# A change to a kernel

A Trainium2 kernel in raw Bass. Each change is traced through the code before it is run; then its result is given, and at the end why.

## The inputs

From the reference program:

~~~python
kernel_name = 'mk_seq_preln_d1_jaxref_r8_e315f4'
~~~

The reference program's inputs, by name, type and shape:

~~~text
L0_attn_x: float32 [1, 2048, 128]
L0_attn_W_in: float32 [576, 128]
L0_attn_dw_weight: float32 [256, 4]
L0_attn_dw_bias: float32 [256]
L0_attn_W_bc: float32 [4096, 256]
L0_attn_W_out: float32 [128, 256]
L0_attn_skip: float32 [256]
L0_attn_A_log: float32 [32, 32]
L0_attn_dt_bias: float32 [32]
L0_ffn_W1: float32 [512, 128]
L0_ffn_b1: float32 [512]
L0_ffn_W2: float32 [128, 512]
L0_ffn_b2: float32 [128]
L0_ffn_scale: float32 []
~~~

## The kernel

This version passes the check below. Parts that the changes do not touch are left out, as marked.

~~~python
from contextlib import ExitStack
import numpy as np
import concourse.bass as bass
from concourse import mybir
F32 = mybir.dt.float32
BF16 = mybir.dt.bfloat16
ALU = mybir.AluOpType
ACT = mybir.ActivationFunctionType
P = 128
T = 2048
DM = 128
DI = 256
NH = 32
NS = 32
DH = DI // NH
KC = 4
FF = 512
L = 32
M = L // 2
TB = 256
NB = T // TB
CH = TB // L
G = NH // 4
GC = G * CH
HG = GC // 2
HU = HG * L
HALO = (KC - 1) * CH
TT = T // P
NQ = 4
U = G * TB
LN_EPS = 1e-5
NORM_EPS = 1e-8
DT_MIN, DT_MAX, K_MAX = 1e-4, 0.1, 0.5
FG = 4
FT = T // FG
def mixer_kernel(nc, a):
    with ExitStack() as ctx:
        def sb(name, shape, dt=F32):
            return ctx.enter_context(nc.sbuf_tensor(name, shape, dt))
        def sem(name):
            return ctx.enter_context(nc.semaphore(name))
# ... lines 42 to 55 left out
        one = sb("one", [P, 1])
# ... lines 57 to 68 left out
        rt = sb("rt", [P, TB])
        rt_hi = sb("rt_hi", [P, TB], BF16)
        rt_mid = sb("rt_mid", [P, TB], BF16)
        rt3 = sb("rt3", [3 * NH, 2, 2, TB], BF16)
        pd = sb("pd", [P, L + 1, GC])
        pi = sb("pi", [P, L + 1, GC])
        AB = sb("AB", [P, 2, L + 1, GC])
# ... lines 76 to 78 left out
        ZS = sb("ZS", [P, 2, 2, L + 1, GC])
        Z, S = ZS[:, 0], ZS[:, 1]
        to_end = sb("to_end", [P, 2, 2, G, CH + 1])
        across = sb("across", [P, 2, 2, G, CH])
        part = sb("part", [P, 2, 2, G, CH])
        E = sb("E", [P, 2, 2, HU])
        C = sb("C", [P, 2, 2, HU])
# ... lines 86 to 90 left out
        V = sb("V", [P, 2, TB])
        GS = sb("GS", [P, 2, TB])
        YG = sb("YG", [P, 2, TB])
        SV = sb("SV", [P, 2, TB])
# ... lines 95 to 97 left out
        VT = E[:, 1, 1, HU // 2:].rearrange("p (a c l) -> p a c l", a=2, l=L)
# ... lines 99 to 101 left out
        EF = [raw_flat[:, 1 - comp].rearrange("p (a l) -> p a l", l=L) for comp in range(2)]
        ET = E[:, :, :, :].rearrange("p k h (a l) -> p k (h a) l", l=L)
        GM = [E[:, 0, gh].rearrange("p (a l) -> p a l", l=L) for gh in range(2)]
        C_rows = C[:, :, :, :].rearrange("p k h (g c l) -> p k (h g) c l", l=L, c=CH)
        T0, T1 = (AB[:, 0].rearrange("p l a -> p (l a)")[:, HU * i:HU * i + HU] for i in range(2))
        VD = E[:, 1, 1, 0:HU // 2]
        def over_time(x):
            return x.rearrange("p (g l c) -> p g l c", l=L, c=CH)
        def by_chunk_rows(x):
            return x.rearrange("p (g c l) -> p g l c", l=L, c=CH)
        def steps(x, gh, first):
            return x[:, first:first + L, HG * gh:HG * gh + HG].rearrange("p l (g c) -> p g l c", c=CH)
# ... lines 114 to 132 left out
        ps = ctx.enter_context(nc.psum_tensor("ps", [P, 8, 512], F32))
        psf = ps[:, :, :].rearrange("p b c -> p (b c)")
        def slot(gh):
            return psf[:, 1024 * gh:1024 * gh + 1024]
# ... lines 137 to 161 left out
        begun = sem("begun")
        coef_used = sem("coef_used")
        rec_m = sem("rec_m")
        rec_a = sem("rec_a")
        val_mm = sem("val_mm")
        gate_ready = sem("gate_ready")
        v_ready = sem("v_ready")
        vt_ready = sem("vt_ready")
        w_mm = sem("w_mm")
        sq_ready = sem("sq_ready")
        raw_ready = sem("raw_ready")
        nrm_mm = sem("nrm_mm")
        root = sem("root")
        rt_step = sem("rt_step")
        rt3_ready = sem("rt3_ready")
        sv_ready = sem("sv_ready")
        dtv_mm = sem("dtv_mm")
        dtv_used = sem("dtv_used")
        r_mm = sem("r_mm")
        ec = sem("ec")
        ec_pool = sem("ec_pool")
        et_ready = sem("et_ready")
        psi_ready = sem("psi_ready")
        ub_zero = sem("ub_zero")
        ub_ready = sem("ub_ready")
        g_mm = sem("g_mm")
        gm_ready = sem("gm_ready")
        k_mm = sem("k_mm")
        kraw_ready = sem("kraw_ready")
        kin_ready = sem("kin_ready")
        st_step = sem("st_step")
# ... lines 193 to 202 left out
        turned2 = sem("turned2")
        copied2 = sem("copied2")
        outer = sem("outer")
        ffn_ready = sem("ffn_ready")
        biased = sem("biased")
        h_mm = sem("h_mm")
        h_ready = sem("h_ready")
        o_mm = sem("o_mm")
        o_step = sem("o_step")
        stored = sem("stored")
        REC = 2 * 2 * M
        EH = 14
        EC = 2 * EH
        EP = 8
        OPERAND = (0, 1, 3, 2)
        RT = 14
        UNITS = ((2, 0), (3, 0), (2, 1), (3, 1), (0, 0), (1, 0), (0, 1), (1, 1))
        LAST_USE = (7, 8, 3, 4)
        FREE = (None, None, 4, 7, 11, 14, EH + 4, EH + 7)
        PRO_XN = 2 * TT + 2 + 1
        PRO_EXP = 2 * TT + 2 + TT + 4 + 3
        PRO_PAR = PRO_EXP + 14
        PRO_SPLIT = PRO_PAR + 8
        PRO_ACT = 1 + 4 + 4 + 4
        EARLY = TT - 2
        LN_A = 3 * EARLY + 2
        def two_ways(tile, after, before, r):
            which, at = after
            v = tile[:, which, :, at, r] if len(tile.shape) == 5 else tile[:, which, at, r]
            w = tile[:, before[0], :, before[1], r] if len(tile.shape) == 5 else tile[:, before[0], before[1], r]
            dims = [list(d) for d in v.ap]
            return bass.AP(v.tensor, v.offset, [dims[0], [w.offset - v.offset, 2]] + dims[1:])
# ... lines 235 to 237 left out
        NHEAD = len(head) + 6
        NREST = len(rest)
        @block.sync
        def _(sp):
# ... lines 242 to 254 left out
            def weights(b, gh):
                for q in (2, 3, 0, 1):
                    if not isinstance(b, int) or b or gh:
                        sp.wait_ge(w_mm, 16 * b + 8 * gh - 8 + LAST_USE[q])
                    sp.dma_start(w_ring[:, q, :], a["w_bc"][4 * gh + q]).then_inc(w_slot[q], 16)
# ... lines 260 to 271 left out
            def residual_rows(b):
                sp.wait_ge(x1_ready, b + 1)
                sp.dma_start(xt[:, :, :], xtiles[b]).then_inc(xt_loaded, 16)
            def steps_of(b):
                sp.wait_ge(d_mm, 2 * b)
                sp.dma_start(x4[:, :], x4_blocks[b]).then_inc(x4_ready, 16)
                sp.wait_ge(x4_stored, 64)
                sp.wait_ge(dtv_mm, b)
                sp.dma_start(x4b[:, :], x4b_blocks[b]).then_inc(x4b_ready, 16)
# ... lines 281 to 306 left out
        def _(pe):
            def value(b):
                pe.wait_ge(raw_ready, 16 * b)
                for half in range(2):
                    for tap in range(KC):
                        mm = pe.matmul(ps[:, 7, TB * half:TB * half + TB], w_conv[:, tap, P * half:P * half + P],
                                       xn_flat[:, CH * tap:][:, bass.ds(b * (HALO + TB), TB)],
                                       start=(tap == 0), stop=(tap == KC - 1))
                mm.then_inc(val_mm, 1)
            def gate(b):
                pe.wait_ge(raw_ready, 16 * b + 16)
                for half in range(2):
                    col = DI + P * half
                    mm = pe.matmul(ps[:, 6, TB * half:TB * half + TB], w_in[:, col:col + P],
                                   xn_flat[:, HALO:][:, bass.ds(b * (HALO + TB), TB)], start=True, stop=True)
                mm.then_inc(gate_mm, 1)
            def d_rows(b, gh):
                if gh == 1:
                    pe.wait_ge(x4_ready, 16 * b + 16)
                    pe.wait_ge(gate_ready, b)
                    pe.wait_ge(v_ready, 2 * b + 2)
                else:
                    pe.wait_ge(d_out, 2 * b + 1)
                for g4 in range(4):
                    g = 4 * gh + g4
                    mm = pe.matmul(ps[:, 6 + g4 // 2, TB * (g4 % 2):TB * (g4 % 2) + TB],
                                   coef[:, P * g:P * g + P], x4[:, :], start=True, stop=True)
                mm.then_inc(d_mm, 1)
            def dt_rows(b):
                pe.wait_ge(x4b_ready, 16 * b + 48)
                pe.wait_ge(ec, EC * b)
                for gh in range(2):
                    for g4 in range(4):
                        g = 4 * gh + g4
                        mm = pe.matmul(slot(gh)[:, TB * g4:TB * g4 + TB], sel3[:, P * g:P * g + P], x4b[:, :],
                                       start=True, stop=True)
                    mm.then_inc(dt_mm, 1)
            def dt_inner(b):
                pe.wait_ge(coef_used, 10 * b + 10)
                for half in range(2):
                    mm = pe.matmul(ps[:, 3, TB * half:TB * half + TB], sel_in[:, P * half:P * half + P], x4b[:, :],
                                   start=True, stop=True)
                mm.then_inc(dtv_mm, 1)
            def product(b, gh, u):
# ... lines 351 to 355 left out
                if pair == 0:
                    pe.wait_ge(w_slot[q], 32 * b + 16 * gh + 16)
                if u >= 2 or gh == 1:
                    pe.wait_ge(raw_ready, 16 * b + 8 * gh + u - 1)
                weights = w_ring[:, q].rearrange("p (h c) -> p h c", h=2)
# ... lines 361 to 365 left out
                mm.then_inc(w_mm, 1)
            def sums(b, gh, m):
                if m == 0:
                    if gh == 0:
                        pe.wait_ge(x1_ready, b)
                    else:
                        pe.wait_ge(root, 2 * b + 1)
                pe.wait_ge(sq_ready, 16 * b + 8 * gh + 2 * m + 2)
                for i in range(2):
                    for u in (2 * m, 2 * m + 1):
                        q, pair = UNITS[u]
                        col = 28 - 16 * (q // 2) - 8 * pair - 4 * i
                        mm = pe.matmul(ps[32 * (q % 2):32 * (q % 2) + 32, 4, 0:TB], band[:, col:col + 32],
                                       sq[:, u % 3, TB * i:TB * i + TB], start=(m == 0 and i == 0),
                                       stop=(m == 3 and i == 1))
                mm.then_inc(nrm_mm, 1)
            def scale(b, k):
                gh, q = k // 4, OPERAND[k % 4]
                if k % 4 == 0:
                    pe.wait_ge(rt3_ready, 8 * b + 4 * gh + 4)
                    pe.wait_ge(rt_step, RT * b + 7 * gh + 7)
                if k == 0:
                    pe.wait_ge(coef_used, 10 * b + 10)
                elif k == 1:
                    pe.wait_ge(ub_ready, 4 * b + 4)
                    pe.wait_ge(dtv_used, b + 1)
                else:
                    pe.wait_ge(ec, EC * b + FREE[k])
                for g4 in range(4):
                    col = NS * (16 * (q // 2) + 4 * g4)
                    mm = pe.matmul(slot(k % 2)[:, TB * g4:TB * g4 + TB], sel3[:, col:col + P], rt3[:, gh, q % 2, :],
                                   start=True, stop=True)
                mm.then_inc(r_mm, 1)
            def own_values(b):
                pe.wait_ge(vt_ready, b + 1)
                for gh in range(2):
                    for r in range(4):
                        for j in range(4):
                            g4 = (j + r) % 4
                            col = CH * DH * (4 * gh + g4)
                            mm = pe.matmul(ps[32 * j:32 * j + 32, 2, col:col + CH * DH],
                                           ident[:, 32 * g4:32 * g4 + 32], VT[:, gh, :, DH * j:DH * j + DH],
                                           start=True, stop=True)
                mm.then_inc(ub_mm, 1)
# ... lines 410 to 424 left out
            def inputs_moved(b, gh):
                pe.wait_ge(kraw_ready, 2 * b + gh + 1)
                by_group = ps[:, 5, :].rearrange("p (a g d) -> p a g d", g=4, d=DH)
                for r in range(4):
                    for j in range(4):
                        g4 = (j + r) % 4
                        mm = pe.matmul(by_group[32 * j:32 * j + 32, :, g4, :], ident[:, 32 * g4:32 * g4 + 32],
                                       kraw[:, :, DH * j:DH * j + DH], start=True, stop=True)
                mm.then_inc(kin_mm, 1)
            def scores(b, gh, part):
                if part == 0:
                    pe.wait_ge(ec, EC * b + EH * gh + EH)
                    pe.wait_ge(ec_pool, EP * b + 4 * gh + 4)
                    pe.wait_ge(kin_ready, 2 * b + gh + 1)
# ... lines 439 to 452 left out
            def out_rows(g, c):
                return ps[32 * (g % 4):32 * (g % 4) + 32, 5, (g // 4) * TB + c * L:(g // 4) * TB + c * L + L]
            def outputs_local(b):
                pe.wait_ge(gm_ready, 3 * b + 3)
                for c in range(CH):
                    for g in range(G):
                        gc = g * CH + c
                        mm = pe.matmul(out_rows(g, c), ub[:, gc, :], GM[gc // HG][:, gc % HG, :], start=(c == 0 and g < 4), stop=False)
                mm.then_inc(local_mm, 1)
            def outputs_state(b, first):
                pe.wait_ge(vb_ready, 8 * b + first + 5)
                for c in range(first, first + 4):
                    for g in range(G):
                        pe.matmul(out_rows(g, c), vb[:, c % 4, 0, g, :], C_rows[:, 0, g, c, :], start=False, stop=False)
                        mm = pe.matmul(out_rows(g, c), vb[:, c % 4, 1, g, :], C_rows[:, 1, g, c, :], start=False,
                                       stop=(c == CH - 1 and g >= 4))
                    mm.then_inc(y_mm, 1)
            def projection(b):
                pe.wait_ge(root, 2 * b + 4 if not isinstance(b, int) or b + 1 < NB else 2 * NB)
                pe.wait_ge(yg_step, 2 * b + 2)
                for i in range(2):
                    for half in range(2):
                        mm = pe.matmul(ps[:, 4, DM * i:DM * i + DM], YG[:, half, P * i:P * i + P], w_out[:, half, :],
                                       start=(half == 0), stop=(half == 1))
                mm.then_inc(out_mm, 1)
# ... lines 478 to 567 left out
            def turn_tiles(i0, i1):
                for i in range(i0, i1):
                    pe.wait_ge(ln2, (2 * EARLY + 3 + i) if i < EARLY else (LN_A + 7 + i - EARLY))
                    pe.transpose(psf[:, DM * i:DM * i + DM], xn2[:, i, :], ident[:, :]).then_inc(turned2, 1)
            def outer_products():
                pe.wait_ge(lt_moved, 16)
                pe.wait_ge(copied2, 2)
                def token(t):
                    return lt[0:1, (t - 1) * DM:t * DM]
                for r in range(4):
                    pe.matmul(ps[:, 0, DM * r:DM * r + DM], token(2 + 2 * r), token(1 + 2 * r), start=True, stop=True)
                for r in range(4):
                    out = ps[:, 1, :].rearrange("p (q o) -> p q o", q=4)[:, :, 32 * r:32 * r + 32]
                    mm = pe.matmul(out, token(10 + 2 * r), token(9 + 2 * r).rearrange("o (k q) -> o q k", q=4),
                                   start=True, stop=True)
                mm.then_inc(outer, 1)
# ... lines 584 to 612 left out
            def hidden(f):
                for hb in range(4):
                    pe.wait_ge(copied2, f + 1)
                    pe.wait_ge(ffn_ready, 2)
                    k = 4 * f + hb
                    if k >= 2:
                        pe.wait_ge(h_ready, k - 1)
                    pe.matmul(ps[:, 6 + k % 2, :], w1[:, P * hb:P * hb + P], xn2T[:, FT * f:FT * f + FT],
                              start=True, stop=True).then_inc(h_mm, 1)
            def back(f):
                pe.wait_ge(h_ready, 4 * f + 4)
                if f == 0:
                    pe.wait_ge(x1_ready, NB + 1)
                if f >= 2:
                    pe.wait_ge(o_step, 2 * f - 3)
                for i in range(4):
                    for hb in range(4):
                        mm = pe.matmul(ps[:, 4 + f % 2, DM * i:DM * i + DM], hT[:, f % 2, hb, P * i:P * i + P],
                                       w2[:, hb, :], start=(hb == 0), stop=(hb == 3))
                mm.then_inc(o_mm, 1)
# ... lines 633 to 640 left out
        def _(act):
            def d_copies(b):
                for i, gh in enumerate((1, 0)):
                    act.wait_ge(d_mm, 2 * b + i + 1)
                    if i == 0:
                        act.wait_ge(rec_a, REC * b)
                    act.activation(d_rows_of[:, HG * gh:HG * gh + HG, 1:].rearrange("p (g c) l -> p g l c", c=CH),
                                   over_time(psf[:, 3072:4096]), ACT.Copy).then_inc(d_out, 1)
            def products_turned(b):
                act.wait_ge(pd_ready, b + 1)
                if not isinstance(b, int) or b:
                    act.wait_ge(ec, EC * b - EH + 2)
                act.activation(pd[:, :, :], d_rows_of.rearrange("p a l -> p l a"), ACT.Copy).then_inc(pd_turned, 1)
                act.wait_ge(pd_turned, b + 1)
                act.activation(d_rows_of, d_rows_of, ACT.Ln).then_inc(ln_ready, 1)
            def inverse_products(b):
                act.wait_ge(ln_ready, b + 1)
                if not isinstance(b, int) or b:
                    act.wait_ge(ec, EC * b - EH + 12)
                    act.wait_ge(psi_ready, 10 * b)
                act.activation(pi[:, :, :].rearrange("p l a -> p a l"), d_rows_of, ACT.Exp,
                               scale=-1.0).then_inc(pi_ready, 1)
            def value(b):
                act.wait_ge(val_mm, b + 1)
                if not isinstance(b, int) or b:
                    act.wait_ge(dtv_used, b)
                    act.wait_ge(sv_ready, 2 * b)
                for half in range(2):
                    act.activation(V[:, half, :], ps[:, 7, TB * half:TB * half + TB], ACT.Silu,
                                   bias=conv_b[:, half:half + 1]).then_inc(v_ready, 1)
            def gate(b):
                act.wait_ge(gate_mm, b + 1)
                act.wait_ge(yg_step, 2 * b)
                act.activation(by_chunk_rows(GS[:, :, :].rearrange("p h t -> p (h t)")), over_time(ps[:, 6, :]),
                               ACT.Silu).then_inc(gate_ready, 1)
            def skipped(b):
                act.wait_ge(v_ready, 2 * b + 2)
                if not isinstance(b, int) or b:
                    act.wait_ge(yg_step, 2 * b - 1)
                for half in range(2):
                    act.activation(SV[:, half, :].rearrange("p (c l) -> p l c", l=L),
                                   V[:, half, :].rearrange("p (l c) -> p l c", c=CH), ACT.Copy,
                                   scale=skip[:, half:half + 1]).then_inc(sv_ready, 1)
            def rows_out(b, gh, u0, u1):
                for u in range(u0, u1):
                    q, pair = UNITS[u]
                    act.wait_ge(w_mm, 16 * b + 8 * gh + u + 1)
                    if u >= 3:
                        act.wait_ge(nrm_mm, 8 * b + 4 * gh + (u - 3) // 2 + 1)
                    elif u == 0 and (not isinstance(b, int) or b or gh):
                        act.wait_ge(nrm_mm, 8 * b + 4 * gh)
                    act.activation(sq[:, u % 3, :], ps[:, 6 + u % 2, :], ACT.Square).then_inc(sq_ready, 1)
                    if not isinstance(b, int) or b:
                        if u == 0:
                            act.wait_ge(ec_pool, EP * b - EP + 4 * gh + 4)
                        elif u == 4:
                            act.wait_ge(g_mm, 3 * b - 1 + gh)
                    act.activation(raw[:, q, gh, 512 * pair:512 * pair + 512], ps[:, 6 + u % 2, :],
                                   ACT.Copy).then_inc(raw_ready, 1)
            def roots(b, part):
                act.wait_ge(nrm_mm, 8 * b + 4 * part + 4)
                if not isinstance(b, int) or b or part:
                    act.wait_ge(rt_step, RT * b + 7 * part)
                act.activation(rt[0:64, :], ps[0:64, 4, 0:TB], ACT.Sqrt).then_inc(root, 1)
            def split_scales(b, part):
                if not isinstance(b, int) or b:
                    act.wait_ge(r_mm, 8 * b + 4 * part - 4)
                for i, src in enumerate((rt_hi, rt_mid)):
                    act.wait_ge(rt_step, RT * b + 7 * part + 3 + 2 * i)
                    for k in range(2):
                        act.activation(rt3[NH * i:NH * i + NH, part, k, :], src[NH * k:NH * k + NH, :],
                                       ACT.Copy).then_inc(rt3_ready, 1)
            def own_values(b):
                act.wait_ge(ub_mm, b + 1)
                if not isinstance(b, int) or b:
                    act.wait_ge(local_mm, b)
                for j in range(4):
                    rows = slice(32 * j, 32 * j + 32)
                    act.activation(ub[rows, :, DH * j:DH * j + DH], ps[rows, 2, :].rearrange("p (a d) -> p a d", d=DH),
                                   ACT.Copy).then_inc(ub_ready, 1)
            def chunk_inputs(b, gh):
                act.wait_ge(k_mm, 2 * b + gh + 1)
                act.wait_ge(kin_mm, 2 * b + gh)
                act.activation(kraw[:, :, :], ps[:, 5, :].rearrange("p (a m) -> p a m", m=4 * DH),
                               ACT.Copy).then_inc(kraw_ready, 1)
            def inputs_moved(b, gh):
                act.wait_ge(kin_mm, 2 * b + gh + 1)
                act.wait_ge(st_ready, 18 * b + 1)
                act.activation(kin[:, :, :, 4 * gh:4 * gh + 4, :].rearrange("p c k g d -> p c k (g d)"),
                               ps[:, 5, :].rearrange("p (c k m) -> p c k m", c=CH, k=2), ACT.Copy).then_inc(kin_ready, 1)
            def spread_states(b, c):
                act.wait_ge(st_ready, 18 * b + 2 * c + 9)
                if c or not isinstance(b, int) or b:
                    act.wait_ge(y_mm, 8 * b + c)
                for j in range(4):
                    rows = slice(32 * j, 32 * j + 32)
                    act.activation(vb[rows, :, :, :, DH * j:DH * j + DH].rearrange("p c k g d -> p (c k g) d"),
                                   hist[rows, c:c + 4].rearrange("p c k g d -> p (c k g) d"),
                                   ACT.Copy).then_inc(vb_ready, 1)
            def first_half(b, before):
# ... lines 741 to 753 left out
                own_values(b)
                split_scales(b, 0)
                roots(b, 1)
            def second_half(b, after):
                skipped(b)
                gate(b)
                if after:
                    value(b + 1)
                    d_copies(b + 1)
                split_scales(b, 1)
                chunk_inputs(b, 0)
                inputs_moved(b, 0)
                if after:
                    next_block(b + 1)
            def next_block(b):
                rows_out(b, 0, 0, 3)
                products_turned(b)
                rows_out(b, 0, 3, 6)
                inverse_products(b)
                rows_out(b, 0, 6, 8)
                roots(b, 0)
# ... lines 775 to 805 left out
            act.wait_ge(ln2, 2 * EARLY + 1)
            act.activation(ln_rstd[:, 0:EARLY], ln_mv[:, 0:EARLY, 1], ACT.Sqrt).then_inc(root2, 1)
            spread_states(NB - 1, 0)
            spread_states(NB - 1, 4)
            act.wait_ge(ln2, LN_A + 5)
            act.activation(ln_rstd[:, EARLY:], ln_mv[:, EARLY:, 1], ACT.Sqrt).then_inc(root2, 1)
            for k in range(4 * FG):
                f, hb = k // 4, k % 4
                act.wait_ge(h_mm, k + 1)
                if hb == 0 and f >= 2:
                    act.wait_ge(o_mm, f - 1)
                act.activation(hT[:, f % 2, hb, :], ps[:, 6 + k % 2, :], ACT.Gelu,
                               bias=b1[:, hb:hb + 1]).then_inc(h_ready, 1)
        @block.gpsimd
        def _(pool):
            def sums(b, gh):
                ec_of, own = EC * b + EH * gh, EP * b + 4 * gh
                pool.wait_ge(ec, ec_of + 6)
                pool.tensor_tensor(by_chunk_rows(raw[:, 0, gh]), over_time(T0), over_time(E[:, 1, gh]),
                                   ALU.subtract).then_inc(ec_pool, 1)
                pool.wait_ge(ec, ec_of + 7)
                pool.tensor_tensor(by_chunk_rows(raw[:, 1, gh]), over_time(E[:, 0, gh]), over_time(T1),
                                   ALU.subtract).then_inc(ec_pool, 1)
                pool.wait_ge(y_mm, 8 * b)
                for comp, part in enumerate((T0, T1)):
                    pool.wait_ge(ec, ec_of + 13 + comp)
                    pool.tensor_tensor(by_chunk_rows(C[:, comp, gh]), over_time(part), over_time(raw[:, 3 - comp, gh]),
                                       ALU.add).then_inc(ec_pool, 1)
            def states(b):
                pool.wait_ge(st_ready, 18 * b + 1)
                pool.wait_ge(psi_ready, 10 * b + 10)
                for i in range(2):
                    m = across[:, i, :, :, 0].unsqueeze(3).broadcast_to([P, 2, G, DH])
                    pool.tensor_tensor(part[:, i], carry[:, :], m, ALU.mult).then_inc(st_step, 1)
                for i, src in enumerate((part[:, 0], part[:, 1])):
                    pool.wait_ge(st_step, 26 * b + 1 + i)
                    pool.tensor_tensor(st[0][:, i], src[:, 0], src[:, 1], ALU.add).then_inc(st_ready, 1)
                pool.wait_ge(kin_ready, 2 * b + 2)
                for c in range(CH):
                    pool.wait_ge(st_ready, 18 * b + 2 * c + 3)
                    pool.tensor_tensor(st_t[:, :], st[c][:, :], kin[:, c], ALU.add).then_inc(st_step, 1)
                    pool.wait_ge(st_step, 26 * b + 3 * c + 3)
                    for i, dst in enumerate((st_z, st_s)):
                        step = across[:, i, :, :, c + 1] if c + 1 < CH else to_end[:, i, :, :, CH]
                        m = step.unsqueeze(3).broadcast_to([P, 2, G, DH])
                        pool.tensor_tensor(dst[:, :], st_t[:, :], m, ALU.mult).then_inc(st_step, 1)
                    for i, src in enumerate((st_z, st_s)):
                        pool.wait_ge(st_step, 26 * b + 3 * c + 4 + i)
                        pool.tensor_tensor(st[c + 1][:, i], src[:, 0], src[:, 1], ALU.add).then_inc(st_ready, 1)
            def links(b):
                pool.wait_ge(rec_a, REC * b + REC)
                pool.wait_ge(pi_ready, b + 1)
                pool.wait_ge(newton, 2 * b + 2)
                last = pi[:, L].rearrange("p (g c) -> p g c", c=CH).unsqueeze(1).broadcast_to([P, 2, G, CH])
                by_chunk = "p k (g c) -> p k g c"
                w_end, s_end, w_0, s_0 = (q[:, :, at].rearrange(by_chunk, c=CH) for at in (L, 0) for q in (Z, S))
                pool.tensor_tensor(to_end[:, 0, :, :, 1:], w_end, last, ALU.mult).then_inc(psi_ready, 1)
                pool.tensor_copy(to_end[:, 1, :, :, 1:], s_end).then_inc(psi_ready, 1)
                pool.wait_ge(psi_ready, 10 * b + 2)
                for i, (start, comp) in enumerate(((s_0, 1), (w_0, 1))):
                    m = start[:, comp].unsqueeze(1).broadcast_to([P, 2, G, CH])
                    pool.tensor_tensor(part[:, i], m, to_end[:, i, :, :, 0:CH], ALU.mult).then_inc(psi_ready, 1)
                pool.wait_ge(psi_ready, 10 * b + 4)
                pool.tensor_tensor(across[:, 0], part[:, 0], part[:, 1], ALU.subtract).then_inc(psi_ready, 1)
                pool.wait_ge(psi_ready, 10 * b + 5)
                for i, (start, comp) in enumerate(((s_0, 0), (w_0, 0))):
                    m = start[:, comp].unsqueeze(1).broadcast_to([P, 2, G, CH])
                    pool.tensor_tensor(part[:, i], m, to_end[:, i, :, :, 0:CH], ALU.mult).then_inc(psi_ready, 1)
                pool.wait_ge(psi_ready, 10 * b + 7)
                pool.tensor_tensor(across[:, 1], part[:, 1], part[:, 0], ALU.subtract).then_inc(psi_ready, 3)
            pool.memset(ub[:, :, :], 0.0).then_inc(ub_zero, 1)
            pool.memset(d_rows_of[:, :, 0], 0.0).then_inc(zeroed, 1)
# ... lines 878 to 880 left out
            pool.wait_ge(head_loaded, 16 * NHEAD)
            pool.tensor_tensor(w_conv[:, :, :], w_conv[:, :, :], w_in[:, 0:DI].unsqueeze(1).broadcast_to([P, KC, DI]), ALU.mult).then_inc(zeroed, 1)
            pool.memset(carry[:, :], 0.0).then_inc(st_ready, 1)
            pool.memset(vb[:, :], 0.0).then_inc(vb_ready, 1)
            for q in range(2):
                for comp in range(2):
                    pool.memset(ZS[:, q, comp, M], 1.0 if q == comp else 0.0).then_inc(zeroed, 1)
            for i in range(2):
                for k in range(2):
                    pool.memset(to_end[:, i, k, :, 0:1], 1.0 if i == k else 0.0).then_inc(zeroed, 1)
            pool.memset(one[:, :], 1.0).then_inc(zeroed, 1)
            pool.wait_ge(pro_act, 1 + 4)
            pool.tensor_copy(halo[:, :, :, 1:], ends[:, :, :, 0:CH - 1]).then_inc(zeroed, 1)
            pool.tensor_copy(halo[:, 1:, :, 0], ends[:, 0:NB - 1, :, CH - 1]).then_inc(zeroed, 1)
            pool.wait_ge(zeroed, 14)
            pool.wait_ge(pro_act, PRO_ACT)
            def operand_sums(b):
                links(b)
                sums(b, 0)
                sums(b, 1)
            operand_sums(0)
            with pool.Fori(1, NB) as b:
                states(b - 1)
                operand_sums(b)
            states(NB - 1)
        @block.vector
        def _(dve):
            def running_products(b):
                dve.wait_ge(d_out, 2 * b + 2)
                if not isinstance(b, int) or b:
                    dve.wait_ge(zero_col, b)
                flat = d_rows_of.rearrange("p a l -> p (a l)")
                dve.tensor_tensor_scan(flat, flat, one[:, 0:1].broadcast_to([P, GC * (L + 1)]), 1.0, ALU.mult, ALU.max
                                       ).then_inc(pd_ready, 1)
            def coefficients(b):
                dve.wait_ge(pd_turned, b + 1)
                dve.wait_ge(ec_pool, EP * b)
                for g in range(G):
                    r = slice(CH * g, CH * g + CH)
                    if g % 4 == 0:
                        dve.wait_ge(dt_mm, 2 * b + 1 + g // 4)
                    dve.scalar_tensor_tensor(out=alpha[:, :, r], in0=over_time(slot(g // 4))[:, g % 4],
                                             scalar=a_ch[:, g:g + 1], in1=pd[:, 0:L, r], op0=ALU.mult,
                                             op1=ALU.mult).then_inc(coef_used, 1)
                dve.wait_ge(pi_ready, b + 1)
                dve.tensor_tensor(bt[:, 1:], pd[:, 1:], pi[:, 1:], ALU.mult).then_inc(newton, 1)
                dve.wait_ge(newton, 2 * b + 1)
                dve.scalar_tensor_tensor(out=pi[:, 1:], in0=bt[:, 1:], scalar=2.0, in1=pi[:, 1:],
                                         op0=ALU.subtract, op1=ALU.mult, reverse0=True).then_inc(newton, 1)
                dve.wait_ge(newton, 2 * b + 2)
                for gh in range(2):
                    dve.tensor_tensor(steps(bt, gh, 1), over_time(slot(gh)), steps(pi, gh, 1),
                                      ALU.mult).then_inc(coef_used, 1)
            def recursion(b, between):
                dve.wait_ge(coef_used, 10 * b + 10)
                for k in range(M):
# ... lines 937 to 939 left out
                    for i, (coefs, src, old, new, op) in enumerate((
                            (((0, on), (1, back + 1)), ((1, on), (0, back + 1)), ((0, on), (1, back + 1)),
                             ((0, on + 1), (1, back)), ALU.subtract),
                            (((1, on + 1), (0, back)), ((0, on + 1), (1, back)), ((1, on), (0, back + 1)),
                             ((1, on + 1), (0, back)), ALU.add))):
                        n = 4 * k + 2 * i
                        for gh in range(2):
                            r = slice(HG * gh, HG * gh + HG)
                            if n:
                                dve.wait_ge(rec_a, REC * b + n - 2 + gh + 1)
                            m = two_ways(AB, *coefs, r).unsqueeze(2).broadcast_to([P, 2, 2, HG])
                            dve.tensor_tensor(rec_t[:, gh], m, two_ways(ZS, *src, r), ALU.mult).then_inc(rec_m, 1)
                        for gh in range(2):
                            r = slice(HG * gh, HG * gh + HG)
                            dve.wait_ge(rec_m, REC * b + n + gh + 1)
                            dve.tensor_tensor(two_ways(ZS, *new, r), two_ways(ZS, *old, r), rec_t[:, gh],
                                              op).then_inc(rec_a, 1)
            def turn_values(b):
                dve.wait_ge(v_ready, 2 * b + 2)
                dve.wait_ge(dtv_mm, b + 1)
                dve.tensor_tensor(by_chunk_rows(VD), over_time(V[:, :, :].rearrange("p a b -> p (a b)")),
                                  over_time(ps[:, 3, :]), ALU.mult).then_inc(dtv_used, 1)
                dve.wait_ge(dtv_used, b + 1)
                dve.transpose(VT[:, :].rearrange("p a b c -> p (a b c)"), VD).then_inc(vt_ready, 1)
            def row_scales(b, part):
                dve.wait_ge(root, 2 * b + part + 1)
                n, own = RT * b + 7 * part, rt[0:64, :]
                dve.tensor_scalar(own, own, NORM_EPS, None, ALU.add).then_inc(rt_step, 1)
                dve.wait_ge(rt_step, n + 1)
                dve.reciprocal(own, own).then_inc(rt_step, 1)
                dve.wait_ge(rt_step, n + 2)
                if part or not isinstance(b, int) or b:
                    dve.wait_ge(rt3_ready, 8 * b + 4 * part)
                dve.tensor_copy(rt_hi[0:64, :], own).then_inc(rt_step, 1)
                dve.wait_ge(rt_step, n + 3)
                dve.tensor_tensor(own, own, rt_hi[0:64, :], ALU.subtract).then_inc(rt_step, 1)
                dve.wait_ge(rt_step, n + 4)
                dve.tensor_copy(rt_mid[0:64, :], own).then_inc(rt_step, 1)
                dve.wait_ge(rt_step, n + 5)
                if not isinstance(b, int) or b:
                    dve.wait_ge(r_mm, 8 * b + 4 * part - 4)
                for k in range(2):
                    rows = slice(NH * k, NH * k + NH)
                    dve.tensor_tensor(rt3[2 * NH:3 * NH, part, k, :], rt[rows, :], rt_mid[rows, :],
                                      ALU.subtract).then_inc(rt_step, 1)
            def operands(b, gh, after_e=lambda: None, after_t=lambda: None, after_scale=lambda: None):
                n, r = EC * b + EH * gh, 8 * b + 4 * gh
                A, B = over_time(slot(0)), over_time(slot(1))
                def step(out, x, y):
                    dve.tensor_tensor(out, x, y, ALU.mult).then_inc(ec, 1)
                dve.wait_ge(r_mm, r + 1)
                step(slot(0), raw[:, 0, gh], slot(0))
                dve.wait_ge(ec, n + 1)
                step(A, A, steps(pd, gh, 0))
                dve.wait_ge(ec, n + 2)
                if gh == 0:
                    dve.wait_ge(k_mm, 2 * b)
                else:
                    dve.wait_ge(ub_mm, b + 1)
                step(over_time(E[:, 1, gh]), A, steps(S[:, 0], gh, 0))
                dve.wait_ge(local_mm, b)
                step(over_time(E[:, 0, gh]), A, steps(S[:, 1], gh, 0))
                after_e()
                dve.wait_ge(r_mm, r + 2)
                step(slot(1), raw[:, 1, gh], slot(1))
                dve.wait_ge(ec, n + 5)
                if gh == 1:
                    dve.wait_ge(ec_pool, EP * b + 4)
                step(over_time(T0), B, steps(Z[:, 0], gh, 1))
                step(over_time(T1), B, steps(Z[:, 1], gh, 1))
                after_t()
                dve.wait_ge(r_mm, r + 3)
                step(slot(0), raw[:, 3, gh], slot(0))
                dve.wait_ge(ec, n + 8)
                step(over_time(raw[:, 3, gh]), A, steps(S[:, 0], gh, 1))
                dve.wait_ge(r_mm, r + 4)
                step(slot(1), raw[:, 2, gh], slot(1))
                dve.wait_ge(ec, n + 10)
                step(over_time(raw[:, 2, gh]), A, steps(S[:, 1], gh, 1))
                after_scale()
                step(B, B, steps(pi, gh, 1))
                dve.wait_ge(ec, n + 12)
                dve.wait_ge(ec_pool, EP * b + 4 * gh + 2)
                step(over_time(T0), B, steps(Z[:, 0], gh, 1))
                step(over_time(T1), B, steps(Z[:, 1], gh, 1))
            def turn_b(b, gh):
                for comp in (1, 0):
                    dve.wait_ge(ec_pool, EP * b + 4 * gh + 2 - comp)
                    dve.transpose(E[:, comp, gh], raw[:, 1 - comp, gh]).then_inc(et_ready, 1)
            def mask_scores(b, part):
                dve.wait_ge(g_mm, 3 * b + part + 1)
                gm, scored = (GM[0][:, 16 * part:16 * part + 16], ps[:, 5, :]) if part < 2 else (GM[1], slot(0))
                dve.tensor_tensor(gm, scored.rearrange("p (a l) -> p a l", l=L),
                                  causal[:, :].unsqueeze(1).broadcast_to([P, gm.shape[1], L]), ALU.mult).then_inc(gm_ready, 1)
            def gated(b):
                dve.wait_ge(y_mm, 8 * b + 8)
                dve.wait_ge(sv_ready, 2 * b + 2)
                dve.wait_ge(out_mm, b)
                flat = YG[:, :, :].rearrange("p h t -> p (h t)")
                dve.tensor_tensor(flat, SV[:, :, :].rearrange("p h t -> p (h t)"), ps[:, 5, :], ALU.add).then_inc(yg_step, 1)
                dve.wait_ge(yg_step, 2 * b + 1)
                dve.wait_ge(gate_ready, b + 1)
                dve.tensor_tensor(YG[:, :, :], YG[:, :, :], GS[:, :, :], ALU.mult).then_inc(yg_step, 1)
            def residual(b):
                dve.wait_ge(out_mm, b + 1)
                dve.wait_ge(xt_loaded, 16 * b + 16)
                dve.tensor_tensor(x1_flat[:, bass.ts(b, TB)], ps[:, 4, 0:TB], xt[:, :, :].rearrange("p i d -> p (i d)"),
                                  ALU.add).then_inc(x1_ready, 1)
            count = [0]
            def link(ins):
                count[0] += 1
                ins.then_inc(pro, 1)
                dve.wait_ge(pro, count[0])
# ... lines 1053 to 1063 left out
            for i in range(TT):
                dve.tensor_scalar(xin[:, i, :], xin[:, i, :], ln_mv[:, i, 0:1], ln_rstd[:, i:i + 1],
                                  ALU.subtract, ALU.mult).then_inc(pro, 1)
            count[0] += TT
            dve.wait_ge(head_loaded, 16 * NHEAD)
# ... lines 1069 to 1114 left out
                def after_e(gh):
                    if gh == 0 and before:
                        residual(b - 1)
                    elif gh == 1:
                        if after:
                            running_products(b + 1)
                        mask_scores(b, 0)
# ... lines 1122 to 1139 left out
            def layernorm(i0, i1, n, part):
# ... lines 1141 to 1151 left out
                for i in range(i0, i1):
                    dve.tensor_scalar(xn2[:, i, :], x1[:, i, :], ln_mv[:, i, 0:1], ln_rstd[:, i:i + 1],
                                      ALU.subtract, ALU.mult).then_inc(ln2, 1)
            def bias(i0, i1):
                dve.wait_ge(ffn_w, 16 * 5)
                dve.wait_ge(ln2, LN_A if i0 == 0 else LN_A + 8)
                dve.tensor_tensor(x1[:, i0:i1], x1[:, i0:i1], b2b.unsqueeze(1).broadcast_to([P, i1 - i0, DM]),
                                  ALU.add).then_inc(biased, 1)
            def copy_turned(f):
                dve.wait_ge(turned2, 4 * f + 4)
                dve.tensor_copy(xn2T[:, 512 * f:512 * f + 512], ps[:, f, :]).then_inc(copied2, 1)
# ... lines 1163 to 1174 left out
            dve.scalar_tensor_tensor(out=w2, in0=ps[:, 1, :].rearrange("p (b o) -> p b o", b=4), scalar=scale,
                                     in1=w2, op0=ALU.mult, op1=ALU.add).then_inc(ffn_ready, 1)
            residual(NB - 1)
            dve.wait_ge(x1_ready, NB + 1)
# ... lines 1179 to 1186 left out
_SHAPES = {"x": (T, DM), "w_in": (DM, 2 * DI + 2 * NH), "w_bc": (2 * NQ, P, 8 * P), "w_out": (P, 2, DM),
# ... lines 1188 to 1190 left out
def kernel(**inputs):
# ... lines 1192 to 1198 left out
    def halves(v):
        return v.reshape((2, P) + v.shape[1:]).swapaxes(0, 1)
    rows = _np.arange(P)
# ... lines 1202 to 1217 left out
    for name, shape in _SHAPES.items():
# ... lines 1219 to 1221 left out
        args[name] = nc.dram_tensor(f"in_{name}", shape, F32, kind="ExternalInput").ap()
    args["x4"] = nc.dram_tensor("x4_scratch", (P, T), F32, kind="Internal").ap()
    args["x4b"] = nc.dram_tensor("x4b_scratch", (3 * NH, T), BF16, kind="Internal").ap()
    args["y"] = nc.dram_tensor("out_y", (T, DM), F32, kind="ExternalOutput").ap()
# ... lines 1226 to 1229 left out
~~~

## The check

Each version is built for the chip and then run in the instruction-level simulator with its race detector on. The run must end, and the outputs must be finite and agree with the reference within bounds. A version can fail by a data race, a semaphore race, a deadlock, NaN or inf, wrong values, a read of memory that it has not written, or a refusal by the build. The simulator fills memory that was never written with NaN and refuses most reads of bytes that still belong to an earlier tile.

## Change 1, to the kernel above

~~~diff
--- before.py
+++ after.py
@@ -174,6 +174,7 @@
         root = sem("root")
         rt_step = sem("rt_step")
         rt3_ready = sem("rt3_ready")
+        split = sem("split")
         sv_ready = sem("sv_ready")
         dtv_mm = sem("dtv_mm")
         dtv_used = sem("dtv_used")
@@ -215,7 +216,7 @@
         EC = 2 * EH
         EP = 8
         OPERAND = (0, 1, 3, 2)
-        RT = 14
+        RT = 4
         UNITS = ((2, 0), (3, 0), (2, 1), (3, 1), (0, 0), (1, 0), (0, 1), (1, 1))
         LAST_USE = (7, 8, 3, 4)
         FREE = (None, None, 4, 7, 11, 14, EH + 4, EH + 7)
@@ -383,7 +384,7 @@
                 gh, q = k // 4, OPERAND[k % 4]
                 if k % 4 == 0:
                     pe.wait_ge(rt3_ready, 8 * b + 4 * gh + 4)
-                    pe.wait_ge(rt_step, RT * b + 7 * gh + 7)
+                    pe.wait_ge(split, 10 * b + 5 * gh + 5)
                 if k == 0:
                     pe.wait_ge(coef_used, 10 * b + 10)
                 elif k == 1:
@@ -700,13 +701,13 @@
             def roots(b, part):
                 act.wait_ge(nrm_mm, 8 * b + 4 * part + 4)
                 if not isinstance(b, int) or b or part:
-                    act.wait_ge(rt_step, RT * b + 7 * part)
+                    act.wait_ge(split, 10 * b + 5 * part)
                 act.activation(rt[0:64, :], ps[0:64, 4, 0:TB], ACT.Sqrt).then_inc(root, 1)
             def split_scales(b, part):
                 if not isinstance(b, int) or b:
                     act.wait_ge(r_mm, 8 * b + 4 * part - 4)
                 for i, src in enumerate((rt_hi, rt_mid)):
-                    act.wait_ge(rt_step, RT * b + 7 * part + 3 + 2 * i)
+                    act.wait_ge(split, 10 * b + 5 * part + 1 + 2 * i)
                     for k in range(2):
                         act.activation(rt3[NH * i:NH * i + NH, part, k, :], src[NH * k:NH * k + NH, :],
                                        ACT.Copy).then_inc(rt3_ready, 1)
@@ -818,7 +819,7 @@
                                bias=b1[:, hb:hb + 1]).then_inc(h_ready, 1)
         @block.gpsimd
         def _(pool):
-            def sums(b, gh):
+            def sheared(b, gh):
                 ec_of, own = EC * b + EH * gh, EP * b + 4 * gh
                 pool.wait_ge(ec, ec_of + 6)
                 pool.tensor_tensor(by_chunk_rows(raw[:, 0, gh]), over_time(T0), over_time(E[:, 1, gh]),
@@ -826,11 +827,31 @@
                 pool.wait_ge(ec, ec_of + 7)
                 pool.tensor_tensor(by_chunk_rows(raw[:, 1, gh]), over_time(E[:, 0, gh]), over_time(T1),
                                    ALU.subtract).then_inc(ec_pool, 1)
+            def added(b, gh):
+                ec_of = EC * b + EH * gh
                 pool.wait_ge(y_mm, 8 * b)
                 for comp, part in enumerate((T0, T1)):
                     pool.wait_ge(ec, ec_of + 13 + comp)
                     pool.tensor_tensor(by_chunk_rows(C[:, comp, gh]), over_time(part), over_time(raw[:, 3 - comp, gh]),
                                        ALU.add).then_inc(ec_pool, 1)
+            def split_scales(b, part):
+                own = rt[0:64, :]
+                n = 10 * b + 5 * part
+                if part or not isinstance(b, int) or b:
+                    pool.wait_ge(rt3_ready, 8 * b + 4 * part)
+                pool.wait_ge(rt_step, RT * b + 2 * part + 2)
+                pool.tensor_tensor(rt_hi[0:64, :], own, own, ALU.max).then_inc(split, 1)
+                pool.wait_ge(split, n + 1)
+                pool.tensor_tensor(own, own, rt_hi[0:64, :], ALU.subtract).then_inc(split, 1)
+                pool.wait_ge(split, n + 2)
+                pool.tensor_tensor(rt_mid[0:64, :], own, own, ALU.max).then_inc(split, 1)
+                pool.wait_ge(split, n + 3)
+                if not isinstance(b, int) or b:
+                    pool.wait_ge(r_mm, 8 * b + 4 * part - 4)
+                for k in range(2):
+                    rows = slice(NH * k, NH * k + NH)
+                    pool.tensor_tensor(rt3[2 * NH:3 * NH, part, k, :], rt[rows, :], rt_mid[rows, :],
+                                       ALU.subtract).then_inc(split, 1)
             def states(b):
                 pool.wait_ge(st_ready, 18 * b + 1)
                 pool.wait_ge(psi_ready, 10 * b + 10)
@@ -895,9 +916,13 @@
             pool.wait_ge(zeroed, 14)
             pool.wait_ge(pro_act, PRO_ACT)
             def operand_sums(b):
+                split_scales(b, 0)
                 links(b)
-                sums(b, 0)
-                sums(b, 1)
+                sheared(b, 0)
+                split_scales(b, 1)
+                added(b, 0)
+                sheared(b, 1)
+                added(b, 1)
             operand_sums(0)
             with pool.Fori(1, NB) as b:
                 states(b - 1)
@@ -963,25 +988,10 @@
                 dve.transpose(VT[:, :].rearrange("p a b c -> p (a b c)"), VD).then_inc(vt_ready, 1)
             def row_scales(b, part):
                 dve.wait_ge(root, 2 * b + part + 1)
-                n, own = RT * b + 7 * part, rt[0:64, :]
+                n, own = RT * b + 2 * part, rt[0:64, :]
                 dve.tensor_scalar(own, own, NORM_EPS, None, ALU.add).then_inc(rt_step, 1)
                 dve.wait_ge(rt_step, n + 1)
                 dve.reciprocal(own, own).then_inc(rt_step, 1)
-                dve.wait_ge(rt_step, n + 2)
-                if part or not isinstance(b, int) or b:
-                    dve.wait_ge(rt3_ready, 8 * b + 4 * part)
-                dve.tensor_copy(rt_hi[0:64, :], own).then_inc(rt_step, 1)
-                dve.wait_ge(rt_step, n + 3)
-                dve.tensor_tensor(own, own, rt_hi[0:64, :], ALU.subtract).then_inc(rt_step, 1)
-                dve.wait_ge(rt_step, n + 4)
-                dve.tensor_copy(rt_mid[0:64, :], own).then_inc(rt_step, 1)
-                dve.wait_ge(rt_step, n + 5)
-                if not isinstance(b, int) or b:
-                    dve.wait_ge(r_mm, 8 * b + 4 * part - 4)
-                for k in range(2):
-                    rows = slice(NH * k, NH * k + NH)
-                    dve.tensor_tensor(rt3[2 * NH:3 * NH, part, k, :], rt[rows, :], rt_mid[rows, :],
-                                      ALU.subtract).then_inc(rt_step, 1)
             def operands(b, gh, after_e=lambda: None, after_t=lambda: None, after_scale=lambda: None):
                 n, r = EC * b + EH * gh, 8 * b + 4 * gh
                 A, B = over_time(slot(0)), over_time(slot(1))
~~~

### Trace

1. Hunks in order.
- New semaphore `split`.
- `RT` goes from 14 to 4.
- PE `scale` waits `split` 10b+5gh+5 where it waited `rt_step`.
- ACT `roots` waits `split` 10b+5part; ACT `split_scales` waits `split` 10b+5part+1 and +3.
- Pool `sums` becomes `sheared` and `added`; a Pool `split_scales` writes `rt_hi`, `rt`, `rt_mid` and `rt3[64:96]`.
- `operand_sums` is reordered.
- DVE `row_scales` keeps only the add and the reciprocal.

2. Counts. DVE increments `rt_step` twice a part, four a block, so `RT = 4` fits. Block 0 part 0 gives 2, part 1 gives 4; block 3 part 1 ends at 16; block 7 ends at 32. Pool waits `RT*b + 2*part + 2`: 2, 4, 16, 32. DVE waits `n + 1` with `n = RT*b + 2*part`: 1, 3, 15, 31. `split` gains 1+1+1+2 = 5 a part: 5, 10, and 80 after block 7. PE's `10*b + 5*gh + 5` gives 5, 10 and 80. All three agree.

3. Removed DVE waits. `n + 2` becomes Pool's `rt_step` wait. The `rt3_ready` wait at 8b+4part moves to Pool before `rt_hi` is rewritten. The chained `rt_step` waits become `split` n+1, n+2, n+3. The `r_mm` wait at 8b+4part-4 moves to Pool before `rt3[64:96]`. Each has a counterpart.

4. Is `rt` overwritten by the next Sqrt while Pool still reads it? The last Pool readers are the two `rt3` subtractions, which bring `split` to 10b+5part+5. `roots(b, 1)` waits 10b+5 and `roots(b+1, 0)` waits 10b+10. DVE touches `rt` only after `root`, so it inherits the order.

5. `rt_hi` and `rt_mid`. ACT reads `rt_hi` after `split` n+1 and `rt_mid` after n+3, the increments of exactly their writers. The next `rt_hi` write waits for all four ACT copies through `rt3_ready`. Pool's own read of `rt_hi` is complete by its n+2 wait. The next `rt_mid` write comes after `rt_step`, hence after `root`, hence after `split` n+5, which covers Pool's readers.

6. Could a different increment meet a `split` wait? Only Pool increments it. Of the last two increments of a part, nobody waits for n+4, only n+5. The first increment of the next part needs `rt_step`, which needs the `root` that waited for n+5. No threshold is met early.

7. Reads across Pool cores. The second subtraction reads partitions 32 to 63 and writes 64 to 95, so several cores could be involved. The Trainium skill's GPSIMD reference says consecutive Pool instructions are no barrier between cores, and a producer's semaphore must be waited. `pool.wait_ge(split, n + 3)` covers both `rt` and `rt_mid`. The two subtractions write disjoint `k` columns.

8. Legality. All operands are in SBUF, so the PSUM ban is not touched. Both inputs of each subtraction start at the same partition (0 or 32), and the output at 64. fp32 minus bf16 with a bf16 output was the old DVE form. `max(own, own)` returns `own`, rounded on the bf16 write, so hi/mid/low values are as before. The skill does not say that Pool refuses an output on other partitions or this cast; some uncertainty stays here.

9. Names. `part` is a parameter in Pool's `split_scales`, hiding the SBUF tensor `part` only there, where that tensor is unused. `added` takes `ec_of` from its own line. `own` in `sheared` is unused.

10. Does Pool order deadlock in part 0? `split_scales(b, 0)` now stands before `links(b)` and, in the loop, after `states(b-1)`. Its `rt_step` needs `roots(b, 0)`, in ACT's `next_block(b)`; that waits `split` 10b, given by Pool's `split_scales(b-1, 1)` in the previous trip. `links(b)` feeds `psi_ready`, read by `inverse_products(b+1)` and later states, nothing that row scale 0 needs.

11. `states(b-1)` waits `kin_ready` 2b, so `kin_mm` for (b-1, 1). Could PE's `scale(b, 0)`, now dependent on Pool after `states(b-1)`, stand ahead of that matmul? `first_half` and the PE loop are partly left out. The printed `second_half` moves only gh 0. If `first_half` holds gh 1 ahead of `split_scales(b, 0)`, then the old `scale(b, 0)`, needing `rt3_ready` 8b+4, already had to follow that PE move. Also `operands(b, 0)` waits `k_mm` 2b before its third step. The new edge appears to agree with the existing order, though the hidden lines decide the exact placement.

12. `residual(b-1)` needs `projection(b-1)`, which waits `root` 2b+2, hence `roots(b, 1)` and `split` 10b+5. Pool reaches that after `states(b-1)`, which waits neither for that projection nor the residual. No circle.

13. Part 1. Pool runs `sheared(b, 0)`, then `split_scales(b, 1)`, then `added(b, 0)`. `operands(b, 0)` waits `ec_pool` 8b+2, supplied by `sheared(b, 0)` before Pool can stall. `row_scales(b, 1)` must precede `operands(b, 1)`, whose first wait is `r_mm` 8b+5. The first wait for `ec_pool` 8b+4 on DVE is inside `operands(b, 1)`. So the row scale does not need `added(b, 0)`. `roots(b, 1)` needs rows whose `ec_pool` waits reach at most 8b. With b=0: `ec` 6 and 7, shears, `rt_step` 4, `split` 10, then adds at `ec` 13 and 14.

14. `ec_pool` order per half is still shear, shear, add, add: 1 to 4, then 5 to 8. `C` is still behind `y_mm` 8b, and `T0`/`T1` reuse behind `ec_pool` 8b+4.

15. First trip: part 0 skips `rt3_ready`, as nothing older read `rt_hi`, and both parts skip `r_mm`, as nothing older read the slice of `rt3` that they write. Part 1 waits `rt3_ready` 4. Last trip: b=7 part 1 waits `rt3_ready` 60, `rt_step` 32 and `r_mm` 56, all produced. One semaphore more is no space concern.

16. Weighing: all printed counts and hazards close. The riskiest access is Pool's rewrite of `rt_hi` against ACT's copies, closed by `pool.wait_ge(rt3_ready, 8 * b + 4 * part)`. What remains is the hidden PE order behind `states(b-1)` and the shifted-partition Pool write. The forecast is a pass.

Verdict before the run: it passes the check (chance of passing: 82 in 100).

### Result

The version was refused by the build.

~~~text
AssertionError: tensor_tensor on nc.gpsimd: max with in0 dt.float32, in1 dt.float32 and out dt.bfloat16 has no Pool-engine datapath: with a floating-point out the Pool engine runs only pow, or add, subtract and mult on floating-point inputs (neuron-cc: NCC_IBIR766 "the Pool engine only supports pow/add/subtract/mult for float TensorTensor", or NCC_IXCG966 / NCC_IXCG083 when in0 is a 32- or 64-bit integer); use nc.vector.tensor_tensor
  line 820, in mixer_kernel: @block.gpsimd
  line 926, in _: operand_sums(0)
  line 919, in operand_sums: split_scales(b, 0)
  line 843, in split_scales: pool.tensor_tensor(rt_hi[0:64, :], own, own, ALU.max).then_inc(split, 1)
~~~

## Trying a fix

The message refuses `pool.tensor_tensor(rt_hi[0:64, :], own, own, ALU.max)`: both inputs are float32, the output is bfloat16, and with a floating-point output the Pool engine runs only pow, add, subtract and mult. The build stops in the first `operand_sums(0)`, in `split_scales(b, 0)`, before any wait or count can matter. Change 1 set it off by writing the old DVE `tensor_copy` to `rt_hi` as a maximum of `own` with itself. The line that writes `rt_mid` has the same operator and dtypes and would be refused next. The repair can supply a rounding move from float32 to bfloat16 that Pool can run, at both places, with the same operands and `split` increments. `pool.tensor_copy`, already used on this queue for `to_end` and `halo`, restores the original operation and keeps the split on Pool.

~~~diff
--- before.py
+++ after.py
@@ -841,9 +841,9 @@
                     pool.wait_ge(rt3_ready, 8 * b + 4 * part)
                 pool.wait_ge(rt_step, RT * b + 2 * part + 2)
-                pool.tensor_tensor(rt_hi[0:64, :], own, own, ALU.max).then_inc(split, 1)
+                pool.tensor_copy(rt_hi[0:64, :], own).then_inc(split, 1)
                 pool.wait_ge(split, n + 1)
                 pool.tensor_tensor(own, own, rt_hi[0:64, :], ALU.subtract).then_inc(split, 1)
                 pool.wait_ge(split, n + 2)
-                pool.tensor_tensor(rt_mid[0:64, :], own, own, ALU.max).then_inc(split, 1)
+                pool.tensor_copy(rt_mid[0:64, :], own).then_inc(split, 1)
                 pool.wait_ge(split, n + 3)
                 if not isinstance(b, int) or b:
~~~

Both refused maxima become copies, and the three remaining subtractions take floating-point inputs, which the message allows. Each copy reads and writes the same bytes as before and still adds one to `split`, so 5 a part and 80 in all stand. Remaining risks are a refusal of the casting copy or of the output at partition 64, and a circle through left-out lines, since `split_scales(b, 0)` follows `states(b - 1)`. The printed waits show none, so a pass is likelier. Chance of passing: 80 in 100.

The patched version failed with a data race.

~~~text
RaceCondition: Serialization hazard (Pool instruction with Q7 core 0 reading SBUF partitions 32-47 then Pool instruction with Q7 core 2 reading SBUF partitions 32-47): the earlier instruction is Pool instruction #27 and engine Pool is only synchronized with Pool instructions through #25 when the current instruction issues; two Q7 cores both reading, or both writing, the same 16 SBUF partitions at the same time can corrupt data and hang the Pool engine (seen on trn2 hardware). Make the Pool engine wait for the earlier instruction's completion before it issues the current one.
Earlier instruction:
I-4700 :  PL TensorTensor out=[dt.bfloat16@rt3_set+65792:[[1024, 32], [1, 256]]] in=[dt.float32@rt_set+8192:[[256, 32], [1, 256]], dt.bfloat16@rt_mid_set+8192:[[256, 32], [1, 256]]] op=AluOpType.subtract  update:S[split]++1
Current instruction:
[cut]
~~~

### A second try, on top of the first

The first fault is gone: the build accepts the copies, and a hazard it hid now shows. Earlier instruction #27 subtracts from `rt` at offset 8192 over 32 rows of 256, partitions 32 to 63, so it is the `k = 1` pass, in which core 0 reads partitions 32-47. Pool is synchronized only through #25, the `rt_mid` copy covered by `pool.wait_ge(split, n + 3)`. The current instruction is cut; its core 2 on 32-47 fits an operand starting at partition 0, likely the first 128-partition product in `links(b)`. Change 1 put the shifted subtractions on Pool with no wait behind them. Pool must wait for `split` n + 5, both completions. At the end of `split_scales` one wait serves `links(b)` after part 0 and `added(b, 0)` after part 1.

~~~diff
--- before.py
+++ after.py
@@ -853,4 +853,5 @@
                     pool.tensor_tensor(rt3[2 * NH:3 * NH, part, k, :], rt[rows, :], rt_mid[rows, :],
                                        ALU.subtract).then_inc(split, 1)
+                pool.wait_ge(split, n + 5)
             def states(b):
                 pool.wait_ge(st_ready, 18 * b + 1)
~~~

The wait at n + 5 needs all five increments of the part, so #26 and #27 have ended before any full-width Pool instruction issues. Both subtractions write partitions 64 to 95 with the same two cores, and they issue behind n + 3, so the pair should need nothing between them. The wait rests only on earlier Pool work and adds no circle. A deadlock or another hazard through left-out lines, met later in the run, remains possible. Chance of passing: 80 in 100.

The patched version passed the check.

The run confirms both copies and the closing wait together; it was in the simulator, not on a chip. For the check the patch cures the refusal and then the hazard between cores. The second cause's "no wait behind them" is too wide: `links(b)` waits for `rec_a`, `pi_ready` and `newton`, but not for `split`. Given up is the overlap of the last subtractions with the next Pool instruction. The place of the wait was not tested alone.

## Why change 1 failed

The rule that decides the refusal comes from the message: Pool's `tensor_tensor` with a floating-point output has no `max`. Before the change these moves were DVE `tensor_copy` instructions.

The second fault has its own rule. Pool's Q7 cores are counted from the start partition of the operand, so an operand that starts at partition 32 gives its first 16 partitions to another core than a full-width operand does. The printed Pool instructions of the first kernel start at partition 0, and the shifted subtractions ran on DVE.

On a chip. The build refuses this version, so no program exists and nothing reaches a chip.

The trace in hindsight. Step 8 went wrong first. It found `max(own, own)` arithmetically harmless and tested memory, partitions and the cast, but not whether Pool has `max` for floats. The printed kernel held a hint: every other Pool `tensor_tensor` shown uses `ALU.mult`, `ALU.add` or `ALU.subtract`, and plain moves use `tensor_copy`. The hint does not state the rule, which the message gives.

Step 7 looked across cores only for a read of what another core wrote. It did not ask which core serves partitions 32 to 47 in the `k = 1` subtraction and which serves them in the next full-width instruction. Step 6 noted that the waits are for n+5, but those stand on PE and ACT; none stood on Pool behind its own subtractions. So step 16's "all printed counts and hazards close" was too strong. Its doubt about the shifted-partition write pointed at the right lines for another reason: the patched version keeps that write and passes.

Step 10 names `inverse_products(b+1)` as a reader of `psi_ready`, which is right, and the "later states" are Pool's own `states(b)`, in the same queue. The counts in steps 2 and 15 recount correctly: `split` ends at 80 and `rt_step` at 32.

To carry over. When elementwise work moves to Pool, check each ALU op with its input and output dtypes against what Pool supports: a `tensor_tensor` with floating-point output takes only pow, or add, subtract and mult on floating-point inputs.
